# A change to a kernel

A Trainium2 kernel in Tile. Each change is traced through the code before it is run; then its result is given, and at the end why.

## The inputs

From the reference program:

~~~python
kernel_name = 'mk_conv_attn_hybrid_d2_conv_nchw128_231ba3'
~~~

The reference program's inputs, by name, type and shape:

~~~text
x: float32 [4, 128, 64, 64]
L0_conv_w1: float32 [64, 128]
L0_conv_b1: float32 [64]
L0_conv_a1: float32 []
L0_conv_w2: float32 [64, 128]
L0_conv_b2: float32 [64]
L0_conv_a2: float32 []
L0_conv_wa: float32 [128, 128]
L0_conv_ba: float32 [128]
L0_conv_aa: float32 []
L1_attn_Wq: float32 [128, 128]
L1_attn_Wk: float32 [128, 128]
L1_attn_Wv: float32 [128, 128]
L1_ffn_gate_w: float32 [64, 128]
L1_ffn_gate_b: float32 [64]
L1_ffn_weight1: float32 [64, 129, 512]
L1_ffn_weight2: float32 [64, 513, 128]
~~~

## The kernel

This version passes the check below. Parts that the changes do not touch are left out, as marked.

~~~python
from collections import deque
from contextlib import ExitStack
import concourse.bass as bass
import concourse.tile as tile
from concourse import mybir
from concourse.masks import make_identity
from concourse._compat import with_exitstack
F32 = mybir.dt.float32
AF = mybir.ActivationFunctionType
ALU = mybir.AluOpType
AX = mybir.AxisListType
PSUM = bass.MemoryType.PSUM
P = 128
BLK = 512
GN_EPS = 1e-5
LN_EPS = 1e-5
SCORE_COLS = {0: (slice(0, P),), 1: (slice(0, P // 2), slice(P // 2, P))}
@with_exitstack
def tile_unshifted(
    ctx: ExitStack, tc: tile.TileContext, a: dict, out: bass.AP, all_sum, all_inv, top_sum,
    top_inv, watch,
):
    nc = tc.nc
    x = a["x"]
    B, C, S = x.shape
    E, D1, H = a["weight1"].shape
    O = a["weight2"].shape[2]
    CR = a["w12T"].shape[1] // 2
    assert C == P and D1 == P + 1 and O == P and 2 * CR == P and 2 * E == P and B == 4
    NB = S // BLK
    NJ = S // P
    SUB = BLK // P
    NP = NJ // 2
    NG = NP // 2
    NHC = H // P
    GS = C // 32
    const = ctx.enter_context(tc.tile_pool(name="const", bufs=1))
    keep = ctx.enter_context(tc.tile_pool(name="keep", bufs=1))
    small = ctx.enter_context(tc.tile_pool(name="small", bufs=2))
    dram = ctx.enter_context(tc.tile_pool(name="dram", bufs=1, space=bass.MemoryType.DRAM))
    ps_sc = ctx.enter_context(tc.tile_pool(name="ps_sc", bufs=2, space=PSUM))
    ps_av = ctx.enter_context(tc.tile_pool(name="ps_av", bufs=1, space=PSUM))
    ps_ms = ctx.enter_context(tc.tile_pool(name="ps_ms", bufs=2, space=PSUM))
    seq = ctx.enter_context(tc.tile_pool(name="seq", bufs=2))
    ends = {name: ctx.enter_context(ExitStack()) for name in ("blk", "att", "prep")}
    pools = {
        name: ends[name].enter_context(tc.tile_pool(name=name, bufs=2, side=side))
        for name, side in (("blk", "right"), ("att", "right"), ("prep", "right"))
    }
    of_pool = {"q": "att", "xs": "prep", "xn": "prep", "ye": "prep", "te": "prep"}
    def sc_tile(name):
        return ps_sc.tile([P, 2, BLK], F32, tag="sc", name=name)
    def ms_tile(name):
        return ps_ms.tile([P, BLK], F32, tag="ms", name=name)
    def block_tile(tag, name, bufs=2):
        pool = pools[of_pool.get(tag, "blk")]
        return pool.tile([P, BLK], F32, tag=tag, name=name, bufs=bufs)
    def dram_tile(shape, name):
        return dram.tile(shape, F32, tag=name, name=name)
# ... lines 60 to 68 left out
    EG = 4
    packed = [dram_tile([P, 2, EG * H], f"wp_{g}") for g in range(E // EG)]
    e1 = [[dram_tile([CR, BLK], f"e1_{b}_{n}") for n in range(NB)] for b in range(B)]
    def load_block(tag, src, name, bufs):
        t = block_tile(tag, name, bufs)
        nc.sync.dma_start(out=t, in_=src)
        return t
    def x_of(b, n):
        return x[b][:, bass.ts(n, BLK)]
    first_x = seq.tile([P, S], F32, tag="v", name="first_x")
    for n in range(NB):
        part = bass.ts(n, BLK)
        (nc.sync, nc.scalar)[n % 2].dma_start(out=first_x[:, part], in_=x[0][:, part])
    def const_load(name, shape, src, queue=None):
        t = const.tile(shape, F32, tag=name, name=name)
        (queue or nc.scalar).dma_start(out=t, in_=src)
        return t
    w12 = const_load("w12", [P, 2 * CR], a["w12T"], nc.sync)
    b12 = const_load("b12", [P, 1], a["b12"], nc.sync)
    wqT = const_load("wqT_sb", [P, P], a["WqT"], nc.sync)
    wkT = const_load("wkT_sb", [P, P], a["WkT"], nc.sync)
    wv = const_load("wv_sb", [P, P], a["WvT"], nc.sync)
    a12 = const.tile([P, 1], F32, tag="a12", name="a12")
    for i, al in enumerate(("a1", "a2")):
        nc.scalar.dma_start(
            out=a12[i * CR : (i + 1) * CR, :], in_=a[al].partition_broadcast(CR)
        )
    wa = const_load("wa_sb", [P, C], a["waT"])
    ba = const_load("ba_sb", [P, C], a["ba"].partition_broadcast(P))
    aa = const_load("aa_sb", [P, 1], a["aa"].partition_broadcast(P))
    gate = const_load("gate", [P, E], a["gateT"], nc.sync)
    gate_b = const.tile([P, 1], F32, tag="gate_b", name="gate_b")
    w2b = const.tile([P, O], F32, tag="w2b", name="w2b")
    for h in range(2):
        half = slice(h * E, (h + 1) * E)
        nc.sync.dma_start(out=gate_b[half, :], in_=a["gate_b"])
        nc.sync.dma_start(out=w2b[half, :], in_=a["weight2"][:, H, :])
    ident = const.tile([P, P], F32, tag="ident", name="ident")
    make_identity(nc, ident)
    ones = const.tile([P, P], F32, tag="ones", name="ones")
    nc.gpsimd.memset(ones, 1.0)
    mhalf = const.tile([P, SUB], F32, tag="mhalf", name="mhalf")
    nc.gpsimd.memset(mhalf, -0.5)
    last = const.tile([P, P], F32, tag="last", name="last")
# ... lines 113 to 117 left out
    unfold = const.tile([P, P], F32, tag="unfold", name="unfold")
    nc.gpsimd.tensor_sub(unfold, ident, last)
    avg_g = const.tile([P, P], F32, tag="avg_g", name="avg_g")
    nc.gpsimd.memset(avg_g, 1.0 / GS)
    avg_g3 = avg_g.rearrange("p (g i) -> p g i", i=GS)
    nc.gpsimd.affine_select(
        out=avg_g3, in_=avg_g3, compare_op=ALU.is_ge, fill=0.0, base=0,
        pattern=[[-GS, C // GS], [0, GS]], channel_multiplier=1,
    )
    nc.gpsimd.affine_select(
        out=avg_g3, in_=avg_g3, compare_op=ALU.is_ge, fill=0.0, base=GS - 1,
        pattern=[[GS, C // GS], [0, GS]], channel_multiplier=-1,
    )
    def inv_sqrt(dst, var, eps, k, name):
        v = small.tile([P, SUB], F32, tag="iv", name=f"{name}_v")
        y = small.tile([P, SUB], F32, tag="iy", name=f"{name}_y")
        z = small.tile([P, SUB], F32, tag="iz", name=f"{name}_z")
        nc.vector.tensor_scalar(v[:, :k], var, eps, None, op0=ALU.add)
        nc.gpsimd.tensor_tensor(y[:, :k], v[:, :k], mhalf[:, :k], op=ALU.pow)
        nc.vector.tensor_mul(z[:, :k], y[:, :k], y[:, :k])
        nc.vector.tensor_mul(z[:, :k], z[:, :k], v[:, :k])
        nc.vector.tensor_scalar(z[:, :k], z[:, :k], -0.5, 1.5, op0=ALU.mult, op1=ALU.add)
        nc.vector.tensor_mul(dst, y[:, :k], z[:, :k])
    gn = {}
    def group_norm(b, first=None):
        st = small.tile([P, NB, 6], F32, tag="gn_st", name=f"gn_st{b}")
        def pair(i):
            if i == NB // 2:
                return []
            if first is not None:
                return [first[:, bass.ts(2 * i + h, BLK)] for h in range(2)]
            return [
                load_block("xs", x_of(b, 2 * i + h), f"g{b}_{2 * i + h}", 4) for h in range(2)
            ]
        coming = pair(0)
        yield
        for i in range(NB // 2):
            blocks, coming = coming, pair(i + 1)
            for h in range(2):
                nc.vector.bn_stats(out=st[:, 2 * i + h, :], in_=blocks[h])
            yield
        mv = small.tile([P, 2], F32, tag="gn_mv", name=f"gn_mv{b}")
        nc.vector.bn_aggr(out=mv, in_=st.rearrange("p n s -> p (n s)"))
        yield
        pm = ms_tile(f"gn_pm{b}")
        nc.tensor.matmul(pm[:, 0:1], lhsT=avg_g, rhs=mv[:, 0:1], start=True, stop=True)
        ab = const.tile([P, 2], F32, tag=f"gn{b}", name=f"gn{b}")
        nc.vector.tensor_copy(ab[:, 0:1], pm[:, 0:1])
        d = small.tile([P, 2], F32, tag="gn_d", name=f"gn_d{b}")
        nc.vector.tensor_sub(d[:, 0:1], mv[:, 0:1], ab[:, 0:1])
        nc.vector.scalar_tensor_tensor(
            d[:, 1:2], in0=d[:, 0:1], scalar=d[:, 0:1], in1=mv[:, 1:2], op0=ALU.mult, op1=ALU.add
        )
        yield
        pv = ms_tile(f"gn_pv{b}")
        nc.tensor.matmul(pv[:, 0:1], lhsT=avg_g, rhs=d[:, 1:2], start=True, stop=True)
        inv_sqrt(ab[:, 1:2], pv[:, 0:1], GN_EPS, 1, f"gn{b}")
        gn[b] = ab
        yield
    def prelu(outs, y, t, alpha):
        nc.vector.tensor_scalar(t, y, 0.0, alpha, op0=ALU.min, op1=ALU.mult)
        for o, part in outs:
            nc.vector.scalar_tensor_tensor(
                o, in0=part(y), scalar=0.0, in1=part(t), op0=ALU.max, op1=ALU.add
            )
    def normed(b, xb, name):
        xn = block_tile("xn", name)
        nc.vector.tensor_scalar(
            xn, xb, gn[b][:, 0:1], gn[b][:, 1:2], op0=ALU.subtract, op1=ALU.mult
        )
        return xn
    keys, values, queries, resid = {}, {}, {}, {}
    def spread_query(b, n, src):
        queries[b, 0, n] = q = block_tile("q", f"e1_{b}_{n}")
        for h in range(2):
            nc.sync.dma_start(out=q[h * CR : (h + 1) * CR, :], in_=src)
    def conv(b, whole=None, cols=(slice(0, P),)):
        kA = seq.tile([P, NP, P], F32, tag="k", name=f"e2_{b}")
        vT = seq.tile([P, NJ, C], F32, tag="v", name=f"asm{b}")
        keys[b, 0], values[b, 0] = kA, vT
        def block(n):
            if whole is None:
                return load_block("xs", x_of(b, n), f"ck{b}_{n}", 4)
            return whole[:, bass.ts(n, BLK)]
        xb = block(0)
        coming = normed(b, xb, f"xk{b}_0")
        xb = block(1)
        yield
        for n in range(NB):
            xn = coming
            pe = ms_tile(f"pe{b}_{n}")
            for part in cols:
                nc.tensor.matmul(pe[part, :], lhsT=w12[:, part], rhs=xn, start=True, stop=True)
            y, t = block_tile("ye", f"ye{b}_{n}"), block_tile("te", f"te{b}_{n}")
            nc.scalar.activation(y, pe, AF.Identity, bias=b12)
            places = [kA[h * CR : (h + 1) * CR, bass.ts(n, SUB // 2), :] for h in range(2)]
            def chunks(h):
                return lambda z: z[CR:, :].rearrange("c (p h t) -> c p h t", h=2, t=P)[:, :, h, :]
            if whole is not None and n == 0:
                queries[b, 0, n] = q = block_tile("q", f"e1_{b}_{n}")
                prelu(
                    [(q[:CR, :], lambda z: z[:CR, :])]
                    + [(places[h], chunks(h)) for h in range(2)],
                    y, t, a12,
                )
                nc.scalar.copy(q[CR:, :], q[:CR, :])
            else:
                prelu([(y, lambda z: z)], y, t, a12)
                for h in range(2):
                    nc.sync.dma_start(out=places[h], in_=chunks(h)(y))
                nc.sync.dma_start(out=e1[b][n], in_=y[:CR, :])
            if n + 1 < NB:
                coming = normed(b, xb, f"xk{b}_{n + 1}")
            yield
            pa = ms_tile(f"pa{b}_{n}")
            for s in range(SUB):
                for part in cols:
                    nc.tensor.matmul(
                        pa[part, bass.ts(s, P)], lhsT=xn[:, bass.ts(s, P)][:, part], rhs=wa,
                        start=True, stop=True,
                    )
            y2, t2 = block_tile("ye", f"ya{b}_{n}"), block_tile("te", f"ta{b}_{n}")
            y3 = y2.rearrange("p (s c) -> p s c", c=C)
            nc.vector.tensor_tensor(
                y3, pa.rearrange("p (s c) -> p s c", c=C),
                ba.unsqueeze(1).to_broadcast([P, SUB, C]), op=ALU.add,
            )
            prelu(
                [(vT[:, bass.ts(n, SUB), :], lambda z: z.rearrange("p (s c) -> p s c", c=C))],
                y2, t2, aa,
            )
            if n + 2 < NB:
                xb = block(n + 2)
            yield
            yield
    def conv_query(b, n):
        resid[b, 0, n] = load_block("xq", x_of(b, n), f"xq{b}_{n}", 4)
        if (b, 0, n) not in queries:
            spread_query(b, n, e1[b][n])
        yield
    SQ = 32
    def turn(src, t):
        nc.vector.transpose(t, src)
        for q in range(P // SQ):
            yield q, t[bass.ts(q, SQ), :].rearrange("i (s t j) -> i s t j", s=SUB, j=SQ)
    def turn_to_tokens(src, t, dst):
        d = dst.rearrange("(t i) s c -> i s t c", i=SQ)
        for q, part in turn(src, t):
            nc.sync.dma_start(out=d[:, :, :, bass.ts(q, SQ)], in_=part)
    def turn_to_channels(src, t, dst):
        d = dst.rearrange("(t i) (s q j) -> i s t q j", i=SQ, s=SUB, j=SQ)
        for q, part in turn(src, t):
            nc.sync.dma_start(out=d[:, :, :, q, :], in_=part)
    def norm_tokens(src, dst, name):
        nch = dst.shape[2]
        st = small.tile([P, SUB, 6], F32, tag="ln_st", name=f"{name}_st")
        mv = small.tile([P, SUB, 2], F32, tag="ln_mv", name=f"{name}_mv")
        rs = small.tile([P, SUB], F32, tag="ln_rs", name=f"{name}_rs")
        for s in range(SUB):
            nc.vector.bn_stats(out=st[:, s, :], in_=src[:, s, :])
        for s in range(SUB):
            nc.vector.bn_aggr(out=mv[:, s, :], in_=st[:, s, :])
        inv_sqrt(rs, mv[:, :, 1], LN_EPS, SUB, name)
        for s in range(SUB):
            nc.vector.tensor_scalar(
                dst[:, s, :], src[:, s, :nch], mv[:, s, 0:1], rs[:, s : s + 1],
                op0=ALU.subtract, op1=ALU.mult,
            )
    def to_channels(src, dst, name):
        pt = ms_tile(f"{name}_c")
        for s in range(SUB):
            nc.tensor.transpose(pt[:, bass.ts(s, P)], src[:, s, :], ident)
        nc.scalar.copy(dst, pt)
    def attn_keys(b):
        kA = seq.tile([P, S], F32, tag="k", name=f"t{b}")
        vT = seq.tile([P, NJ, C], F32, tag="v", name=f"tt{b}")
        keys[b, 1], values[b, 1] = kA, vT
        nc.gpsimd.memset(vT[:, :, C - 1 : C], 1.0)
        def load_keys(n):
            nc.sync.dma_start(out=kA[:, bass.ts(n, BLK)], in_=t1[b][n])
        def load_tokens_of(n):
            return load_block("xs", x1T[b][n].rearrange("p s c -> p (s c)"), f"ak{b}_{n}", 4)
# ... lines 300 to 318 left out
    HC = C // 2
    mixed = {}
    last_tokens = []
    def mix_values(b):
        vT = values[b, 1]
        mixed[b] = st = seq.tile([P, NP, 3, HC], F32, tag="mixed", name=f"mixed{b}", bufs=1)
# ... lines 325 to 335 left out
    wqk = const.tile([P, P], F32, tag="wqk", name="wqk")
    wvd = const.tile([P, C + 1], F32, tag="wvd", name="wvd")
    wsum = const.tile([P, C + 1], F32, tag="wsum", name="wsum")
    wtwo = const.tile([P, C + 1], F32, tag="wtwo", name="wtwo")
    def weights_qk():
# ... lines 341 to 354 left out
        nc.gpsimd.tensor_copy(wvd[:, C : C + 1], last[:, 0:1])
        lo, hi = slice(0, HC), slice(HC, C)
        for half in (lo, hi):
            nc.gpsimd.tensor_copy(wtwo[half, :], wvd[hi, :])
            nc.gpsimd.tensor_copy(wsum[half, :], wvd[lo, :])
        nc.gpsimd.tensor_add(wsum, wsum, wtwo)
        yield
    def attn_query(b, n):
        resid[b, 1, n] = load_block("xq", x1T[b][n].rearrange("p s c -> p (s c)"), f"xr{b}_{n}", 4)
        yield
        yield
        pq = ms_tile(f"pq{b}_{n}")
        for part in SCORE_COLS[1]:
            nc.tensor.matmul(
# ... lines 369 to 375 left out
    avs, sums = {}, {}
    before = []
    def products():
        if not before:
            return
        b, layer, n, g, pts = before.pop()
        if g == 0:
            avs[b, layer, n] = ps_av.tile([P, 2, BLK], F32, tag="av", name=f"av{b}_{layer}_{n}")
        (rows_products if layer == 0 else mixed_products)(b, n, g, pts)
        if g == NG - 1:
            after.append(finish(b, layer, n))
    def rows_products(b, n, g, pts):
        for i, pt in enumerate(pts):
            for h in range(2):
                j = 2 * (2 * g + i) + h
                for r in range(2):
                    rows = bass.ts(r, CR)
                    nc.tensor.matmul(
                        avs[b, 0, n][:, r, :], lhsT=values[b, 0][rows, j, :], rhs=pt[rows, h, :],
                        start=(j == 0), stop=(j == NJ - 1),
                    )
    HB = BLK // 2
    def mix(pt, name):
        tt = pools["att"].tile([P, 2, BLK], F32, tag="sx", name=name, bufs=4).rearrange(
            "p h (q t) -> p (h q) t", q=2
        )
        p4 = pt.rearrange("p h (q t) -> p h q t", q=2)
        nc.vector.tensor_sub(tt[:, 0:2, :], p4[:, :, 1, :], p4[:, 0, :, :])
        nc.vector.tensor_add(p4[:, 0, 1, :], tt[:, 1, :], p4[:, 0, 0, :])
        nc.vector.tensor_sub(tt[:, 2, :], p4[:, 1, 0, :], p4[:, 0, 1, :])
        return p4, tt
    def mixed_products(b, n, g, pts):
        av = avs[b, 1, n].rearrange("p k (s t) -> p k s t", s=2)
        v, st = values[b, 1], mixed[b]
        def mm(half, bank, slot, lhsT, rhs, first, final):
            nc.tensor.matmul(
                av[bass.ts(half, HC), bank, slot, :], lhsT=lhsT, rhs=rhs, start=first, stop=final,
                skip_group_check=True,
            )
# ... lines 415 to 418 left out
        for i, (p4, tt) in enumerate(pts):
            p = 2 * g + i
            first, final = p == 0, p == NP - 1
            mm(0, 0, 1, v[:, 2 * p + 1, :HC], p4[:, 1, 0, :], first, final)
            mm(1, 1, 0, st[:, p, 0, :], tt[:, 0, :], False, final)
            mm(0, 0, 0, v[:, 2 * p, HC:], p4[:, 1, 1, :], False, final)
            mm(1, 0, 0, st[:, p, 2, :], tt[:, 1, :], first, final)
            mm(0, 1, 0, st[:, p, 1, :], p4[:, 0, 1, :], False, final)
            mm(1, 0, 1, v[:, 2 * p + 1, HC:], tt[:, 2, :], False, final)
    def attention(b, layer):
        kA = keys[b, layer]
        nm = f"{b}_{layer}"
        scale = 1.0 if layer == 0 else 1.0 / C
        for n in range(NB):
            q = queries[b, layer, n]
            for g in range(NG):
                pss, pts = [], []
                for p in (2 * g, 2 * g + 1):
                    ps = sc_tile(f"ps{nm}_{n}_{p}")
                    for h in range(2):
                        if layer == 0:
                            rows = slice(h * CR, (h + 1) * CR)
                            key = kA[rows, p, :]
                        else:
                            rows = slice(0, P)
                            key = kA[:, bass.ts(2 * p + h, P)]
                        for part in SCORE_COLS[layer]:
                            nc.tensor.matmul(
                                ps[part, h, :], lhsT=key[:, part], rhs=q[rows, :],
                                start=True, stop=True,
                            )
                    pss.append(ps)
                for i, ps in enumerate(pss):
                    pt = pools["att"].tile(
# ... lines 453 to 462 left out
                elif g == 0:
                    sums[b, n] = pools["att"].tile(
                        [P, 2, BLK], F32, tag="sx", name=f"sacc{nm}_{n}", bufs=4
                    )
                    nc.vector.tensor_add(sums[b, n], pts[0], pts[1])
                else:
                    for pt in pts:
                        nc.vector.tensor_add(sums[b, n], sums[b, n], pt)
                yield n, g
    after = deque()
    M, cand = {}, {}
    def finish(b, layer, n):
        return (finish_conv if layer == 0 else finish_attn)(b, n)
    def finish_conv(b, n):
        nm = f"{b}_0_{n}"
# ... lines 478 to 485 left out
        t = block_tile("inv", f"st{nm}")
        red = small.tile([P, BLK // SQ], F32, tag="s_red", name=f"s_red{nm}")
        fold = small.tile([SQ, P // SQ, BLK // SQ], F32, tag="s_fold", name=f"s_fold{nm}")
        total = small.tile([SQ, BLK // SQ], F32, tag="s_tot", name=f"s_tot{nm}")
        rinv = small.tile([SQ, BLK // SQ], F32, tag="s_inv", name=f"s_inv{nm}")
        nc.vector.transpose(t, c1)
        nc.vector.tensor_reduce(
            red, t.rearrange("p (m k) -> p m k", k=SQ), axis=AX.X, op=ALU.add
        )
        yield
        for k in range(P // SQ):
            nc.scalar.copy(fold[:, k, :], red[bass.ts(k, SQ), :])
        yield
        nc.vector.tensor_reduce(
            total, fold.rearrange("i a m -> i m a"), axis=AX.X, op=ALU.add
        )
        nc.vector.reciprocal(rinv, total)
        nc.gpsimd.tensor_add(all_sum[:SQ, :], all_sum[:SQ, :], total)
        nc.gpsimd.tensor_add(all_inv[:SQ, :], all_inv[:SQ, :], rinv)
        nc.sync.dma_start(out=inv0[b][n].rearrange("(i m) -> i m", i=SQ), in_=rinv)
        yield
        rb = block_tile("inv", f"rb{nm}")
# ... lines 508 to 510 left out
        nc.gpsimd.tensor_mul(
            u.rearrange(by_place, i=SQ), u.rearrange(by_place, i=SQ),
            rb.rearrange("p (i m) -> p m i", i=SQ),
        )
        xp = block_tile("xp", f"xp{nm}")
# ... lines 516 to 518 left out
    def store_tokens(b, n, tb):
        rows = tokens[b][bass.ts(n, BLK), :].rearrange("(s p) c -> p s c", p=P)
        nc.sync.dma_start(out=rows, in_=tb)
    def finish_attn(b, n):
        nm = f"{b}_1_{n}"
        av = avs.pop((b, 1, n))
        u, c0, c1 = (block_tile(t, f"{t}{nm}") for t in ("u", "c0", "c1"))
        sw = block_tile("sw", f"sw{nm}", 1)
        lo, hi = slice(0, HC), slice(HC, C)
        direct, final = b == B - 1 and n >= NB - 2, b == B - 1 and n == NB - 1
        one, two = slice(0, HB), slice(HB, BLK)
        if final:
            nc.scalar.copy(c1, av[:, 1, :])
            nc.vector.tensor_copy(c0, av[:, 0, :])
            nc.scalar.copy(sw[lo, one], av[lo, 1, one])
            nc.vector.tensor_copy(sw[hi, one], av[hi, 0, one])
        else:
            nc.scalar.copy(c0, av[:, 0, :])
            nc.scalar.copy(c1, av[:, 1, :])
            nc.scalar.copy(sw[lo, :], av[hi, 1, :])
            nc.scalar.copy(sw[hi, :], av[lo, 1, :])
            nc.vector.tensor_add(c1, c1, sw)
            nc.vector.tensor_add(u[:, two], c1[:, one], c1[:, two])
            nc.vector.tensor_add(u[:, two], u[:, two], c0[:, one])
            nc.vector.tensor_add(u[:, one], c1[:, two], c0[:, two])
            nc.vector.tensor_add(u[hi, one], u[hi, one], c0[hi, one])
            nc.vector.tensor_add(u[hi, one], u[hi, one], sw[hi, one])
        yield
        xq = resid.pop((b, 1, n)).rearrange("p (s c) -> p s c", c=C)
        xT = xq if final else block_tile("inv", f"xT{nm}").rearrange("p (s c) -> p s c", c=C)
        for k, (s0, ns) in enumerate(((2, 2), (0, 2)) if final else ((0, 3), (3, 1))):
            pv = ms_tile(f"pv{nm}_{k}")[:, : ns * (C + 1)].rearrange("p (s c) -> p s c", c=C + 1)
            for s in range(ns):
                if final:
                    t = bass.ts(s, P)
                    ts = slice(HB + s * P, HB + (s + 1) * P)
                    parts = (
                        ((c1[:, ts], wsum), (c1[:, t], wsum), (c0[:, t], wvd)) if s0
                        else ((c1[:, ts], wsum), (c0[:, ts], wvd), (sw[:, t], wtwo))
                    )
                    for i, (lhsT, rhs) in enumerate(parts):
# ... lines 560 to 563 left out
                for h in range(2):
# ... lines 565 to 568 left out
                    )
            i = slice((b * NB + n) * SUB + s0, (b * NB + n) * SUB + s0 + ns)
            nc.vector.reciprocal(top_inv[:, i], pv[:, :, C])
            for s in range(ns):
                nc.vector.scalar_tensor_tensor(
                    xT[:, s0 + s, :], in0=pv[:, s, :C],
                    scalar=top_inv[:, i.start + s : i.start + s + 1], in1=xq[:, s0 + s, :],
                    op0=ALU.mult, op1=ALU.add,
                )
            nc.vector.tensor_copy(top_sum[:, i], pv[:, :, C])
            if final:
                keep_busy(FILL[1 + k], f"busy_b{k}")
        yield
        tb = pools["blk"].tile([P, SUB, C], F32, tag="tb", name=f"tb{nm}")
        tg = block_tile("c1", f"tg{nm}")
        if direct:
            norm_tokens(xT, tb, f"l2_{b}_{n}")
            if not final:
                store_tokens(b, n, tb)
            xp = block_tile("xp", f"xp{nm}")
            to_channels(xT, xp, f"x2_{b}_{n}")
            nc.scalar.dma_start(out=x2[b][:, bass.ts(n, BLK)], in_=xp)
            if final:
                keep_busy(FILL[3], "busy_c")
            yield
            if final:
                last_tokens.append(tb)
                for h, copy in enumerate((nc.scalar.copy, nc.vector.tensor_copy)):
                    pt = ms_tile(f"l2_{b}_{n}_{h}")[:, :HB]
                    for s in range(SUB // 2):
                        nc.tensor.transpose(
                            pt[:, bass.ts(s, P)], tb[:, h * SUB // 2 + s, :], ident
                        )
                    copy(tg[:, bass.ts(h, HB)], pt)
            else:
                to_channels(tb, tg, f"l2_{b}_{n}")
        else:
            turn_to_channels(
                xT.rearrange("p s c -> p (s c)"), block_tile("xp", f"xt{nm}"),
# ... lines 608 to 621 left out
        if n == 0:
            if b % 2 == 0:
                M[b // 2] = keep.tile([P, S], F32, tag="M", name=f"M{b // 2}")
            cand[b] = small.tile([P, NB, 8], F32, tag="cand", name=f"cand{b}")
        hs = slice((b % 2) * E, (b % 2 + 1) * E)
        pg = ms_tile(f"pg{b}_{n}")
        m = M[b // 2][hs, bass.ts(n, BLK)]
        for h in range(2):
            part = slice(h * E, (h + 1) * E)
            nc.tensor.matmul(
                pg[part, :HB], lhsT=gate, rhs=tg[:, bass.ts(h, HB)], start=True, stop=True
            )
        for h in range(2):
            part = slice(h * E, (h + 1) * E)
            if final and h == 1:
                nc.vector.tensor_scalar(
                    m[:, bass.ts(h, HB)], pg[part, :HB], gate_b[part, :], None, op0=ALU.add
                )
            else:
                nc.scalar.activation(
                    m[:, bass.ts(h, HB)], pg[part, :HB], AF.Identity, bias=gate_b[part, :]
                )
        nc.vector.max(out=cand[b][hs, n, :], in_=m)
        if b == B - 1 and n == NB - 2:
            after.append(early_route(b))
    PAD = 32
    pooled = keep.tile([P, E, B], F32, tag="pooled", name="pooled")
    twin = const.tile([P, E], F32, tag="twin", name="twin")
    nc.gpsimd.tensor_add(twin, ident[:, :E], ident[:, E:])
    inv_tot = keep.tile([P, B // 2], F32, tag="inv_tot", name="inv_tot")
    KH = 4
    def half_of(b):
        return slice((b % 2) * E, (b % 2 + 1) * E)
    def small_tile(tag, b, width, dtype=F32, bufs=2):
        return small.tile([P, width], dtype, tag=tag, name=f"{tag}{b}", bufs=bufs)
    def places(b):
        hs = half_of(b)
        top, neg = small_tile("r_top", b, 8), small_tile("r_neg", b, 1)
        at = small_tile("r_at", b, 8, mybir.dt.uint32)
        nc.vector.max(out=top[hs, :], in_=cand[b][hs].rearrange("p n k -> p (n k)"))
        nc.vector.tensor_scalar(neg[hs, :], top[hs, 0:1], -1.0, None, op0=ALU.mult)
        nc.vector.max_index(out=at[hs, :], in_max=top[hs, :], in_values=M[b // 2][hs, :])
        return top, neg, at
    def gather(b, at, got, count=S):
        rows = small_tile("r_rows", b, KH, mybir.dt.uint32)
        for h in range(2):
            nc.vector.tensor_copy(rows[h * E : (h + 1) * E, :], at[half_of(b), bass.ts(h, KH)])
        for k in range(KH):
            nc.gpsimd.indirect_dma_start(
                out=got[:, bass.ts(k, C)], out_offset=None, in_=tokens[b][:count, :],
                in_offset=bass.IndirectOffsetOnAxis(ap=rows[:, k : k + 1], axis=0),
            )
    def replace(b, top, z):
        return nc.vector.match_replace(
            out=z, in_to_replace=top[half_of(b), :], in_values=M[b // 2][half_of(b), :],
            imm_value=-3.0e38,
        )
    def weights_of(b, top, neg, tot):
        hs = half_of(b)
        w8, wgt = small_tile("r_w8", b, 8), small_tile("r_wgt", b, KH)
        nc.scalar.activation(w8[hs, :], top[hs, :], AF.Exp, bias=neg[hs, :])
        inv = inv_tot[hs, b // 2 : b // 2 + 1]
        nc.vector.reciprocal(inv, tot[hs, 0:1])
        for h in range(2):
            nc.vector.tensor_scalar(
                wgt[h * E : (h + 1) * E, :], w8[hs, bass.ts(h, KH)], inv, None, op0=ALU.mult
            )
        return wgt
    def weigh(got, wgt, halves):
        nc.vector.tensor_scalar(halves, got[:, :C], wgt[:, 0:1], None, op0=ALU.mult)
        for k in range(1, KH):
            nc.vector.scalar_tensor_tensor(
                halves, in0=got[:, bass.ts(k, C)], scalar=wgt[:, k : k + 1], in1=halves,
                op0=ALU.mult, op1=ALU.add,
            )
    def pool_halves(b, halves, dst):
        pq = ms_tile(f"pool{b}")
        nc.tensor.matmul(pq[:, :E], lhsT=halves, rhs=twin, start=True, stop=True)
        nc.vector.tensor_copy(dst[:, :, b], pq[:, :E])
    QUARTERS = [bass.ts(i, S // 4) for i in range(4)]
    def route(b, gap=0):
# ... lines 703 to 705 left out
        top, neg, at = places(b)
        yield from idle(1 + gap)
        z = seq.tile([P, S], F32, tag="k", name=f"z{b}")[hs, :]
        replace(b, top, z)
# ... lines 710 to 712 left out
        for i, part in enumerate(QUARTERS):
# ... lines 714 to 716 left out
            if i % 2 == 1:
                yield
        nc.vector.tensor_reduce(tot[hs, 0:1], tot[hs, :], axis=AX.X, op=ALU.add)
        wgt = weights_of(b, top, neg, tot)
        halves = block_tile("c1", f"halves{b}")[:, :C]
# ... lines 722 to 725 left out
        for i, part in enumerate(QUARTERS):
# ... lines 727 to 733 left out
    def early_route(b):
# ... lines 735 to 737 left out
        at, tot = small_tile("r_at", b, 8, mybir.dt.uint32), small_tile("e_tot", b, NB)
        nc.vector.max(out=top[hs, :], in_=cand[b][hs, : NB - 1].rearrange("p n k -> p (n k)"))
        nc.vector.tensor_scalar(neg[hs, :], top[hs, 0:1], -1.0, None, op0=ALU.mult)
        nc.vector.max_index(out=at[hs, :], in_max=top[hs, :], in_values=m)
        yield
# ... lines 743 to 753 left out
        nc.vector.tensor_reduce(
            tot[hs, NB - 1 : NB], tot[hs, : NB - 1], axis=AX.X, op=ALU.add
        )
        early[b] = top[hs, 0:1], tot[hs, NB - 1 : NB], got
    LOW, HIGH = -3.0e38, 3.0e38
    def last_route(b, dst):
# ... lines 760 to 762 left out
        tokens_b = last_tokens.pop()
        both = cand[b][hs, NB - 2 :, :].rearrange("p n k -> p (n k)")
        top, neg = small_tile("r_top", b, 8), small_tile("r_neg", b, 1)
        tot, scale = small_tile("r_tot", b, 4), small_tile("r_scale", b, 1)
# ... lines 767 to 769 left out
        z = block_tile("u", f"zl{b}")[hs, :]
        nc.vector.max(out=top[hs, :], in_=both)
        nc.vector.tensor_scalar(neg[hs, :], top[hs, 0:1], -1.0, None, op0=ALU.mult)
        nc.scalar.activation(exps, block, AF.Exp, bias=neg[hs, :], accum_out=tot[hs, 1:2])
        nc.scalar.activation(scale[hs, :], early_max, AF.Exp, bias=neg[hs, :])
        nc.scalar.activation(w8[hs, :], both[:, :8], AF.Exp, bias=neg[hs, :])
        nc.vector.match_replace(
            out=rest[hs, :], in_to_replace=top[hs, :], in_values=both, imm_value=LOW
        )
        nc.vector.tensor_tensor(find[hs, :], rest[hs, 8:], both[:, 8:], op=ALU.is_ge)
        nc.vector.tensor_scalar(
            find[hs, :], find[hs, :], 2.0, -1.0, op0=ALU.mult, op1=ALU.add
        )
        nc.vector.scalar_tensor_tensor(
# ... lines 784 to 827 left out
        for part in QUARTERS:
# ... lines 829 to 834 left out
    def pack_weights():
        for e in range(E):
            g, j = divmod(e, EG)
            nc.sync.dma_start(
                out=packed[g][:, 0, bass.ts(j, H)], in_=a["weight1"][e, 0 : D1 - 1, :]
            )
            yield
            nc.sync.dma_start(
                out=packed[g][:, 1, bass.ts(j, NHC * O)].rearrange("p (c o) -> p c o", c=NHC),
                in_=a["weight2"][e, 0:H, :].rearrange("(p c) o -> p c o", c=NHC),
            )
            yield
    FILL = (3, 0, 3, 11, 25)
    FIRST_FILL = (14, 2, 5)
    def keep_busy(k, name):
        t = sc_tile(name)
        for i in range(k):
            tc.keep_in_program_order(
                nc.tensor.matmul(t[:, i % 2, :P], lhsT=ident, rhs=ident, start=True, stop=True)
            )
    def run(gen):
        for _ in gen:
            pass
    def step_after():
        while after:
            try:
                next(after[0])
                return
            except StopIteration:
                after.popleft()
    def idle(k):
        for _ in range(k):
            yield
    def done_after(gen, more=0):
        yield from idle(NG + 1 + more)
        yield from gen
    def chain(*gens):
        for g in gens:
            yield from g
    def query(b, layer, n):
        return conv_query(b, n) if layer == 0 else attn_query(b, n)
# ... lines 876 to 898 left out
    w1bT = const.tile([P, NHC, E], F32, tag="w1bT", name="w1bT")
# ... lines 900 to 925 left out
    place_of, whole, pieces = {}, {}, {}
    def place(i, t):
        if len(t.shape) == 3:
            t = t.rearrange("p j c -> p (j c)")
        whole[i] = t
        for h in range(2):
            pieces[i, h] = [(0, EG, t[:, bass.ts(h, EG * H)])]
    def new_place(i, pool, tag):
        place(i, pool.tile([P, 2 * EG * H], F32, tag=tag, name=f"w{i}"))
    def piece(i, h, t, g):
        t = t.rearrange("p k c -> p (k c)") if len(t.shape) == 3 else t
        got = pieces.setdefault((i, h), [])
        j = sum(k for _, k, _ in got)
        got.append((j, t.shape[1] // H, t))
        load_piece(g, h, got[-1])
    def load_piece(g, h, p):
        j, k, t = p
        nc.sync.dma_start(out=t, in_=packed[g][:, h, j * H : (j + k) * H])
    def load(g, i, h):
        place_of[g, h] = i
        for p in pieces[i, h]:
            load_piece(g, h, p)
    def weights_at(g, h, e):
        for j, k, t in pieces[place_of[g, h], h]:
            if j <= e < j + k:
                return t[:, (e - j) * H : (e - j + 1) * H]
    def att_tile(tag, bufs, name):
        return pools["att"].tile([P, 2, BLK], F32, tag=tag, name=name, bufs=bufs)
    place_of.update(((i, h), i) for i in range(9) for h in range(2))
    place_of[9, 0] = 9
    def first_weights():
# ... lines 957 to 968 left out
        piece(8, 0, extra.tile([P, 2, BLK], F32, tag="w8", name="w8_0"), 8)
# ... lines 970 to 990 left out
    stage(0, 0, chain(group_norm(1), conv(1)), (1, 0), ahead=first_conv, pace=(4, 3))
    packing = pack_weights()
    stage(1, 0, chain(group_norm(2), attn_keys(0), mix_values(0)), (0, 1))
    stage(0, 1, chain(group_norm(3), conv(2, cols=SCORE_COLS[1])), (2, 0), skip=1)
    stage(2, 0, chain(done_after(route(0)), attn_keys(1), mix_values(1)), (1, 1))
    stage(1, 1, conv(3, cols=SCORE_COLS[1]), (3, 0), skip=1)
# ... lines 997 to 999 left out
    extra = ctx.enter_context(tc.tile_pool(name="extra", bufs=1, reuse_waits="tile"))
# ... lines 1001 to 1014 left out
    mixed_place = seq.tile([P, 6 * BLK], F32, tag="mixed", name="mixed_place", bufs=1)
# ... lines 1016 to 1033 left out
    pht = ps_av.tile([P, 2, BLK], F32, tag="av", name="pht")
    hps, hTs, pos = {}, {}, {}
    def first_product(g):
        ph = ms_tile(f"ph{g}")
        for j in range(EG):
            nc.tensor.matmul(
                ph[bass.ts(j, PAD), :], lhsT=pooledT[:, g * EG + j, :],
                rhs=weights_at(g, 0, j), start=True, stop=True,
            )
        hps[g] = hp = block_tile("c0", f"hp{g}")
        nc.vector.tensor_copy(hp, ph)
# ... lines 1045 to 1078 left out
    def by_expert(q, osb):
        pt = ms_tile(f"pot{q}")
        for k in range(EG):
            nc.tensor.transpose(pt[:, bass.ts(k, P)], osb[:, k, :], ident)
        nc.vector.tensor_copy(
            outT[:, :, bass.ts(q, EG * EG)].rearrange("p b (k j) -> p k j b", j=EG),
            pt.rearrange("p (k j b) -> p k j b", k=EG, j=EG)[:, :, :, 0:B],
        )
# ... lines 1087 to 1107 left out
    WIDE = 2 * BLK
    HS = S // 2
# ... lines 1110 to 1120 left out
    for i in range(B // 2):
# ... lines 1122 to 1125 left out
        oe = small.tile([P, O], F32, tag="oe", name=f"oe{i}")
# ... lines 1127 to 1147 left out
def tile_general(ctx: ExitStack, tc: tile.TileContext, a: dict, out: bass.AP):
    nc = tc.nc
    x = a["x"]
    B, C, S = x.shape
    E, D1, H = a["weight1"].shape
    O = a["weight2"].shape[2]
    CR = a["w12T"].shape[1] // 2
    assert C == P and D1 == P + 1 and O == P and 2 * CR == P and 2 * E == P
    NB = S // BLK
    NJ = S // P
    SUB = BLK // P
    NP = NJ // 2
    NHC = H // P
    const = ctx.enter_context(tc.tile_pool(name="const", bufs=1))
    keep = ctx.enter_context(tc.tile_pool(name="keep", bufs=1))
    tmp = ctx.enter_context(tc.tile_pool(name="tmp", bufs=2))
    small = ctx.enter_context(tc.tile_pool(name="small", bufs=2))
    ps_sc = ctx.enter_context(tc.tile_pool(name="ps_sc", bufs=2, space=PSUM))
    ps_av = ctx.enter_context(tc.tile_pool(name="ps_av", bufs=2, space=PSUM))
    ps_ms = ctx.enter_context(tc.tile_pool(name="ps_ms", bufs=2, space=PSUM))
    def sc_tile(name):
        return ps_sc.tile([P, 2, BLK], F32, tag="sc", name=name)
    def ms_tile(name):
        return ps_ms.tile([P, BLK], F32, tag="ms", name=name)
    X = []
    for b in range(B):
        t = keep.tile([P, S], F32, tag=f"x{b}", name=f"x{b}")
# ... lines 1175 to 1178 left out
    def const_load(name, shape, src):
        t = const.tile(shape, F32, tag=name, name=name)
        nc.scalar.dma_start(out=t, in_=src)
        return t
    w12 = const_load("w12_sb", [P, P], a["w12T"])
    wa = const_load("wa_sb", [P, C], a["waT"])
# ... lines 1185 to 1190 left out
    a12 = const.tile([P, 1], F32, tag="a12", name="a12")
    gate = const.tile([P, 2, E], F32, tag="gate", name="gate")
    gate_b = const.tile([P, 1], F32, tag="gate_b", name="gate_b")
    w2b = const.tile([P, O], F32, tag="w2b", name="w2b")
# ... lines 1195 to 1203 left out
    ident = const.tile([P, P], F32, tag="ident", name="ident")
    make_identity(nc, ident)
    ones = const.tile([P, P], F32, tag="ones", name="ones")
    nc.gpsimd.memset(ones, 1.0)
    avg_c = const.tile([P, P], F32, tag="avg_c", name="avg_c")
    nc.gpsimd.memset(avg_c, 1.0 / C)
    eps = const.tile([P, 1], F32, tag="eps", name="eps")
    nc.gpsimd.memset(eps, LN_EPS)
    gn_eps = const.tile([P, 1], F32, tag="gn_eps", name="gn_eps")
    nc.gpsimd.memset(gn_eps, GN_EPS)
    G = 32
    GS = C // G
    avg_g = const.tile([P, P], F32, tag="avg_g", name="avg_g")
# ... lines 1217 to 1226 left out
    w1bT = const.tile([P, E, NHC], F32, tag="w1bT", name="w1bT")
# ... lines 1228 to 1233 left out
    M = [keep.tile([P, S], F32, tag=f"m{i}", name=f"m{i}") for i in range((B + 1) // 2)]
    pooledT = keep.tile([P, E, B], F32, tag="pooledT", name="pooledT")
    def group_norm(b):
        st = small.tile([P, NB, 6], F32, tag="gn_st", name=f"gn_st{b}")
        for n in range(NB):
            nc.vector.bn_stats(out=st[:, n, :], in_=X[b][:, bass.ts(n, BLK)])
        mv = small.tile([P, 2], F32, tag="gn_mv", name=f"gn_mv{b}")
# ... lines 1241 to 1243 left out
        ab = const.tile([P, 2], F32, tag=f"gn{b}", name=f"gn{b}")
        nc.vector.tensor_copy(ab[:, 0:1], pm[:, 0:1])
        d = small.tile([P, 2], F32, tag="gn_d", name=f"gn_d{b}")
# ... lines 1247 to 1252 left out
        sd = small.tile([P, 1], F32, tag="gn_sd", name=f"gn_sd{b}")
# ... lines 1254 to 1256 left out
    def layer_norm(b, n, name):
# ... lines 1258 to 1260 left out
        xc = tmp.tile([P, BLK], F32, tag="xc", name=f"{name}_xc")
        nc.vector.tensor_sub(xc, xb, pm)
        sq = tmp.tile([P, BLK], F32, tag="sq", name=f"{name}_sq")
# ... lines 1264 to 1266 left out
        sd = tmp.tile([P, BLK], F32, tag="sd", name=f"{name}_sd")
# ... lines 1268 to 1271 left out
    def attention(b, layer, qA, kA, vT, K, scale, row):
        K2 = K + 1 if row else K
        mx, shifts, avs, sums, pts = {}, {}, {}, {}, {}
        nm = f"{b}_{layer}"
        def max_unit(n, u):
            ic, jb = divmod(u, NP // SUB)
            if u == 0:
                mx[n] = small.tile([P, SUB, NP // SUB], F32, tag="mx", name=f"mx{nm}_{n}")
# ... lines 1280 to 1288 left out
        def shift(n):
            neg = small.tile([P, SUB], F32, tag="neg", name=f"neg{nm}_{n}")
            nc.vector.tensor_reduce(neg, mx[n], axis=AX.X, op=ALU.max, negate=True)
            pb = ms_tile(f"pb{nm}_{n}")
            for ic in range(SUB):
                dg = small.tile([P, P], F32, tag="dg", name=f"dg{nm}_{n}_{ic}")
# ... lines 1295 to 1298 left out
            else:
                shifts[n] = tmp.tile([P, BLK], F32, tag="mb", name=f"mb{nm}_{n}")
                nc.scalar.copy(shifts[n], pb)
        def prob_unit(n, p):
# ... lines 1303 to 1310 left out
            pt = tmp.tile([P, 2, BLK], F32, tag="pt", name=f"pt{nm}_{n}_{p}", bufs=3)
# ... lines 1312 to 1318 left out
            if p == 1:
                sums[n] = tmp.tile([P, 2, BLK], F32, tag="sacc", name=f"sacc{nm}_{n}")
# ... lines 1321 to 1323 left out
        def av_unit(n, p):
            if p == 0:
                avs[n] = ps_av.tile([P, BLK], F32, tag="av", name=f"av{nm}_{n}")
            for h in range(2):
                nc.tensor.matmul(
                    avs[n], lhsT=vT[:, 2 * p + h, :], rhs=pts[n, p][:, h, :],
                    start=(p == 0 and h == 0), stop=(p == NP - 1 and h == 1),
                )
        def finish(n):
            pd = ms_tile(f"pd{nm}_{n}")
            for h in range(2):
                nc.tensor.matmul(pd, lhsT=ones, rhs=sums[n][:, h, :], start=(h == 0), stop=(h == 1))
            r = tmp.tile([P, BLK], F32, tag="fin", name=f"fin{nm}_{n}")
            nc.vector.reciprocal(r, pd)
            nc.vector.tensor_mul(r, avs[n], r)
            xb = X[b][:, bass.ts(n, BLK)]
            nc.vector.tensor_add(xb, xb, r)
# ... lines 1341 to 1354 left out
    def prelu(outs, y, t, alpha):
        nc.vector.tensor_scalar(t, y, 0.0, alpha, op0=ALU.min, op1=ALU.mult)
        for o, part in outs:
            nc.vector.scalar_tensor_tensor(
                o, in0=part(y), scalar=0.0, in1=part(t), op0=ALU.max, op1=ALU.add
            )
    def conv_projections(b, gn, qA, kA, vT):
        nc.vector.memset(kA[CR : CR + 1, :], 1.0)
        for n in range(NB):
            cols = bass.ts(n, BLK)
            xn = tmp.tile([P, BLK], F32, tag="xc", name=f"xn{b}_{n}")
# ... lines 1366 to 1370 left out
            y = tmp.tile([P, BLK], F32, tag="sd", name=f"ye{b}_{n}")
            t = tmp.tile([P, BLK], F32, tag="sq", name=f"te{b}_{n}")
# ... lines 1373 to 1382 left out
            y2 = tmp.tile([P, SUB, C], F32, tag="sd", name=f"ya{b}_{n}")
            t2 = tmp.tile([P, SUB, C], F32, tag="sq", name=f"ta{b}_{n}")
# ... lines 1385 to 1389 left out
    def attn_projections(b, qA, kA, vT):
        for n in range(NB):
# ... lines 1392 to 1398 left out
            pv = ps_av.tile([P, BLK], F32, tag="av", name=f"pv{b}_{n}")
# ... lines 1400 to 1406 left out
    def route(b, zt, mT, tok):
        hs = slice((b % 2) * E, (b % 2 + 1) * E)
        m = M[b // 2][hs, :]
        for n in range(NB):
            cols = bass.ts(n, BLK)
            t = layer_norm(b, n, f"ln2_{b}_{n}")
            pg = ps_av.tile([P, BLK], F32, tag="av", name=f"pg{b}_{n}")
# ... lines 1414 to 1421 left out
        neg = small.tile([P, 1], F32, tag="r_neg", name=f"r_neg{b}")
        tot = small.tile([P, 1], F32, tag="r_tot", name=f"r_tot{b}")
        top = small.tile([P, 8], F32, tag="r_top", name=f"r_top{b}")
# ... lines 1425 to 1432 left out
        per = BLK // E
# ... lines 1434 to 1440 left out
        pp = ps_av.tile([P, BLK], F32, tag="av", name=f"pp{b}")
# ... lines 1442 to 1446 left out
    gn = {0: group_norm(0)}
    with tc.tile_pool(name="seq", bufs=1) as seq:
        def seq_tile(tag, name):
            return seq.tile([P, S], F32, tag=tag, name=name)
# ... lines 1451 to 1465 left out
    EG = 4
    outT = keep.tile([P, B, E], F32, tag="outT", name="outT")
    with tc.tile_pool(name="wts", bufs=3) as wts:
        po = ps_av.tile([P, E * B], F32, tag="av", name="po")
        for g in range(E // EG):
            e0 = g * EG
            w1 = wts.tile([P, EG, H], F32, tag="w1", name=f"w1_{g}")
# ... lines 1473 to 1475 left out
            w2 = wts.tile([P, EG, NHC, O], F32, tag="w2", name=f"w2_{g}")
# ... lines 1477 to 1491 left out
            hb = small.tile([P, EG * NHC, B], F32, tag="hb", name=f"hb{g}")
            bias = w1bT[:, e0 : e0 + EG, :].rearrange("p e h -> p (e h)").unsqueeze(2)
            nc.vector.tensor_tensor(hb, ph4, bias.to_broadcast([P, EG * NHC, B]), op=ALU.add)
            hT = small.tile([P, EG * NHC, B], F32, tag="hT", name=f"hT{g}")
# ... lines 1496 to 1507 left out
        for i in range((B + 1) // 2):
# ... lines 1509 to 1512 left out
            oe = small.tile([P, O], F32, tag="oe", name=f"oe{i}")
            nc.vector.tensor_add(oe, pe[:, :O], w2b)
            for h in range(2):
                b = 2 * i + h
                hs = slice(h * E, (h + 1) * E)
                for n in range(0, NB, 2):
# ... lines 1519 to 1525 left out
                    y = tmp.tile([P, 2 * BLK], F32, tag="pt", name=f"y{b}_{n}", bufs=3)
                    nc.vector.tensor_add(y, X[b][:, cols], px.rearrange("p k c -> p (k c)"))
                    nc.sync.dma_start(out=out[b][:, cols], in_=y)
SAFE_SUM = 1e30
SAFE_INV = 1e25
SAFE_RATIO = 256.0
@with_exitstack
def tile_conv_attn_hybrid(ctx: ExitStack, tc: tile.TileContext, a: dict, out: bass.AP):
    nc = tc.nc
    guard = ctx.enter_context(tc.tile_pool(name="guard", bufs=1))
    all_sum = guard.tile([P, BLK // 32], F32, tag="all_sum", name="all_sum")
    all_inv = guard.tile([P, BLK // 32], F32, tag="all_inv", name="all_inv")
    nc.gpsimd.memset(all_sum, 0.0)
    nc.gpsimd.memset(all_inv, 0.0)
    top_sum = guard.tile([P, P], F32, tag="top_sum", name="top_sum")
    top_inv = guard.tile([P, P], F32, tag="top_inv", name="top_inv")
    nc.gpsimd.memset(top_sum, 0.0)
    nc.gpsimd.memset(top_inv, 0.0)
    count = guard.tile([1, 1], mybir.dt.int32, tag="count", name="count")
    ok = guard.tile([P, 4], F32, tag="ok", name="ok")
    def watch(layer, pc=None):
# ... lines 1547 to 1554 left out
        if pc is not None:
            ones = guard.tile([P, 1], F32, tag="ones_g", name="ones_g")
# ... lines 1557 to 1572 left out
def kernel(**inputs):
# ... lines 1574 to 1597 left out
    for name, v in laid.items():
        v = np.ascontiguousarray(v)
        arrays[f"in_{name}_dram"] = v
        args[name] = nc.dram_tensor(
            f"in_{name}_dram", v.shape, mybir.dt.from_np(v.dtype), kind="ExternalInput"
        ).ap()
    out = nc.dram_tensor("out_dram", (n, c, h * w), F32, kind="ExternalOutput").ap()
# ... lines 1605 to 1609 left out
~~~

## The check

Each version is built for the chip and then run in the instruction-level simulator with its race detector on. The run must end, and the outputs must be finite and agree with the reference within bounds. A version can fail by a data race, a semaphore race, a deadlock, NaN or inf, wrong values, a read of memory that it has not written, or a refusal by the build. The simulator fills memory that was never written with NaN and refuses most reads of bytes that still belong to an earlier tile. Tile gives a tile its slot at its first write; tiles of one tag take their slots in the order in which the code first writes them, while other ready work may be reordered; a deadlock over slots is found when the kernel is built. The race detector takes semaphore waits and drains, with what follows from them, as order. Queue order serves between TensorE's matmuls and transposes, except in the row-tile case below; on another engine it does not order a compute instruction's write after an earlier compute instruction's read, whatever the distance. It also counts as data races, when nothing orders them, two engines on one PSUM bank and 32-partition quadrant, reads included; two matmuls from different row tiles of one tiling mode into one bank and quadrant; and two Pool instructions in which different Q7 cores both read or both write the same 16 partitions, the cores being counted from each operand's start partition. A wait on an engine's compute instruction covers its earlier compute instructions. Most reads of SBUF or PSUM bytes last written under another tensor's name are refused, padding included.

## Change 1, to the kernel above

~~~diff
--- before.py
+++ after.py
@@ -128,6 +128,7 @@
         out=avg_g3, in_=avg_g3, compare_op=ALU.is_ge, fill=0.0, base=GS - 1,
         pattern=[[GS, C // GS], [0, GS]], channel_multiplier=-1,
     )
+    SQ = 32
     def inv_sqrt(dst, var, eps, k, name):
         v = small.tile([P, SUB], F32, tag="iv", name=f"{name}_v")
         y = small.tile([P, SUB], F32, tag="iy", name=f"{name}_y")
@@ -159,9 +160,12 @@
         mv = small.tile([P, 2], F32, tag="gn_mv", name=f"gn_mv{b}")
         nc.vector.bn_aggr(out=mv, in_=st.rearrange("p n s -> p (n s)"))
         yield
+        ab = const.tile([P, 2], F32, tag=f"gn{b}", name=f"gn{b}")
+        if first is None:
+            yield from group_norm_turned(b, mv, ab)
+            return
         pm = ms_tile(f"gn_pm{b}")
         nc.tensor.matmul(pm[:, 0:1], lhsT=avg_g, rhs=mv[:, 0:1], start=True, stop=True)
-        ab = const.tile([P, 2], F32, tag=f"gn{b}", name=f"gn{b}")
         nc.vector.tensor_copy(ab[:, 0:1], pm[:, 0:1])
         d = small.tile([P, 2], F32, tag="gn_d", name=f"gn_d{b}")
         nc.vector.tensor_sub(d[:, 0:1], mv[:, 0:1], ab[:, 0:1])
@@ -172,6 +176,36 @@
         pv = ms_tile(f"gn_pv{b}")
         nc.tensor.matmul(pv[:, 0:1], lhsT=avg_g, rhs=d[:, 1:2], start=True, stop=True)
         inv_sqrt(ab[:, 1:2], pv[:, 0:1], GN_EPS, 1, f"gn{b}")
+        gn[b] = ab
+        yield
+    def group_means(src, name):
+        t, m, back = (
+            small.tile([P, SQ], F32, tag=f"gn_{i}", name=f"gn_{i}{name}") for i in "tmb"
+        )
+        nc.vector.transpose(t, src)
+        nc.vector.tensor_reduce(
+            m[:, : SQ // GS], t.rearrange("p (g i) -> p g i", i=GS), axis=AX.X, op=ALU.add
+        )
+        nc.vector.tensor_scalar(
+            t.rearrange("p (g i) -> p g i", i=GS),
+            m[:, : SQ // GS].unsqueeze(2).to_broadcast([P, SQ // GS, GS]), 1.0 / GS, None,
+            op0=ALU.mult,
+        )
+        nc.vector.transpose(back, t)
+        return back
+    def group_norm_turned(b, mv, ab):
+        wide = small.tile([P, SQ], F32, tag="gn_w", name=f"gn_w{b}", bufs=1)
+        d = small.tile([P, 2], F32, tag="gn_d", name=f"gn_d{b}")
+        nc.vector.memset(wide, 0.0)
+        nc.vector.tensor_copy(wide[:, 0:2], mv)
+        means = group_means(wide, f"a{b}")
+        nc.vector.tensor_copy(ab, means[:, 0:2])
+        yield
+        nc.vector.tensor_sub(d[:, 0:1], mv[:, 0:1], ab[:, 0:1])
+        nc.vector.tensor_mul(wide[:, 0:1], d[:, 0:1], d[:, 0:1])
+        means = group_means(wide, f"b{b}")
+        nc.vector.tensor_add(d[:, 1:2], ab[:, 1:2], means[:, 0:1])
+        inv_sqrt(ab[:, 1:2], d[:, 1:2], GN_EPS, 1, f"gn{b}")
         gn[b] = ab
         yield
     def prelu(outs, y, t, alpha):
@@ -191,7 +225,7 @@
         queries[b, 0, n] = q = block_tile("q", f"e1_{b}_{n}")
         for h in range(2):
             nc.sync.dma_start(out=q[h * CR : (h + 1) * CR, :], in_=src)
-    def conv(b, whole=None, cols=(slice(0, P),)):
+    def conv(b, whole=None, cols=None):
         kA = seq.tile([P, NP, P], F32, tag="k", name=f"e2_{b}")
         vT = seq.tile([P, NJ, C], F32, tag="v", name=f"asm{b}")
         keys[b, 0], values[b, 0] = kA, vT
@@ -206,8 +240,12 @@
         for n in range(NB):
             xn = coming
             pe = ms_tile(f"pe{b}_{n}")
-            for part in cols:
-                nc.tensor.matmul(pe[part, :], lhsT=w12[:, part], rhs=xn, start=True, stop=True)
+            if cols:
+                for part in cols:
+                    nc.tensor.matmul(pe[part, :], lhsT=w12[:, part], rhs=xn, start=True, stop=True)
+            else:
+                pa = ms_tile(f"pa{b}_{n}")
+                both_in_rows(xn, pe, pa)
             y, t = block_tile("ye", f"ye{b}_{n}"), block_tile("te", f"te{b}_{n}")
             nc.scalar.activation(y, pe, AF.Identity, bias=b12)
             places = [kA[h * CR : (h + 1) * CR, bass.ts(n, SUB // 2), :] for h in range(2)]
@@ -229,8 +267,9 @@
             if n + 1 < NB:
                 coming = normed(b, xb, f"xk{b}_{n + 1}")
             yield
-            pa = ms_tile(f"pa{b}_{n}")
-            for s in range(SUB):
+            if cols:
+                pa = ms_tile(f"pa{b}_{n}")
+            for s in range(SUB if cols else 0):
                 for part in cols:
                     nc.tensor.matmul(
                         pa[part, bass.ts(s, P)], lhsT=xn[:, bass.ts(s, P)][:, part], rhs=wa,
@@ -250,12 +289,29 @@
                 xb = block(n + 2)
             yield
             yield
+    def both_in_rows(xn, pe, pa):
+        lo, hi = slice(0, CR), slice(CR, P)
+        def to_pe(rows, s, first, final):
+            nc.tensor.matmul(
+                pe[:, bass.ts(s, P)], lhsT=w12[rows, :], rhs=xn[rows, bass.ts(s, P)],
+                start=first and s == 0, stop=final, skip_group_check=True,
+            )
+        def to_pa(rows, s, first, final):
+            nc.tensor.matmul(
+                pa[:, bass.ts(s, P)], lhsT=xn[rows, bass.ts(s, P)], rhs=wa[rows, :],
+                start=first and s == 0, stop=final, skip_group_check=True,
+            )
+        for s in range(SUB):
+            to_pe(lo, s, True, False)
+            to_pa(hi, s, True, False)
+        for s in range(SUB):
+            to_pe(hi, s, False, True)
+            to_pa(lo, s, False, True)
     def conv_query(b, n):
         resid[b, 0, n] = load_block("xq", x_of(b, n), f"xq{b}_{n}", 4)
         if (b, 0, n) not in queries:
             spread_query(b, n, e1[b][n])
         yield
-    SQ = 32
     def turn(src, t):
         nc.vector.transpose(t, src)
         for q in range(P // SQ):
@@ -492,7 +548,6 @@
         nc.vector.tensor_reduce(
             red, t.rearrange("p (m k) -> p m k", k=SQ), axis=AX.X, op=ALU.add
         )
-        yield
         for k in range(P // SQ):
             nc.scalar.copy(fold[:, k, :], red[bass.ts(k, SQ), :])
         yield
~~~

### Trace

1. The diff, hunk by hunk.
- `SQ = 32` moves above `inv_sqrt`; the old definition is deleted. Name only.
- `group_norm`: `ab` is created earlier; with `first is None` it goes to `group_norm_turned` and skips the "ms" tiles `gn_pm`, `gn_pv`.
- New `group_means`, `group_norm_turned`: VectorE only, except for the GpSimd `pow` inside `inv_sqrt`; `small` tags gn_t, gn_m, gn_b (2 slots each), gn_w (1 slot), each [128, 32] fp32.
- `conv`: the default of `cols` becomes None; then `pe` and `pa` (tag "ms", 2 slots) are both created and filled by `both_in_rows` before the first yield.
- `both_in_rows`: K=64 matmuls, rows 0:64 and 64:128, into `pe` and `pa`.
- `finish_conv`: one `yield` removed between the reduce into `red` and the copies into `fold`.

2. Are the bytes read in `group_means` written first? `nc.vector.memset(wide, 0.0)` covers all 32 columns before `tensor_copy(wide[:, 0:2], mv)`. `transpose(t, src)` writes all of `t`. The reduce writes `m[:, :8]` (GS = 128 // 32 = 4, SQ // GS = 8), and only `m[:, :8]` is read. `tensor_scalar` rewrites `t` whole, and `back` is written whole. All operands are fp32 in SBUF and start at partition 0. No unwritten byte is read.

3. Is the arithmetic right? The VectorE transpose works on 32×32 blocks: t[32q+j, i] = wide[32q+i, j]. Partition 32q then holds the means of channels 32q..32q+31 and partition 32q+1 their variances. Groups of 4 adjacent channels lie inside one block. After reduce, scale by 1/4 and transpose back, `means[c, 0]` is the group mean and `means[c, 1]` the group average of the variances. The second call averages d² in column 0, and `d[:, 1:2] = ab[:, 1:2] + means[:, 0:1]` equals the old avg(d² + var). The values match.

4. Slots in `small`. Call "a" takes one slot of gn_t, gn_m, gn_b; its `back` is last read by `tensor_copy(ab, means[:, 0:2])`, so call "b" finds a slot. `wide` with `bufs=1` is last read by the transpose of call "b"; group_norm(1), (2), (3) sit in successive stages, so the next `memset` waits only on an earlier VectorE read. Growth is 7 × 128 B = 896 B per partition; the SBUF total cannot be formed from the printed lines.

5. Which calls take the new matmul path? `stage(0, 0, chain(group_norm(1), conv(1)), ...)` passes no `cols`, so conv(1) runs `both_in_rows` for every n. conv(2) and conv(3) pass `SCORE_COLS[1]` and keep the old code. The call of conv(0) and the body of `stage` are left out.

6. Accumulation flags in `both_in_rows`, SUB = 4. For `pe`: s=0 of the lo pass has `start=first and s == 0` true, which clears the bits of the whole bank on all four quadrants and writes columns 0:128. s=1..3 have start false, find clear bits and overwrite columns 128:256 up to 384:512. The hi pass, start false throughout, finds set bits and adds. `pa` is the same with hi first; it is a separate live tile, so its start clears another bank. This is the idiom of one first flag per bank with disjoint columns, and the sums over 128 rows are complete. Row slices of lhsT and rhs start on the same partition in each call (0 or 64).

7. Slots of "ms". `pe` is first written before `pa`; both are live, which takes both slots. `pe` is freed by `nc.scalar.activation(y, pe, ...)` in the same step. `pa` now lives across one yield, until `tensor_tensor(y3, pa..., ba...)`. Could a cycle form? A tile created by other work during that yield takes the slot of `pe`; a second one could wait for `pa`, whose reader needs a "ye" slot for `y2`, held at most by `y` and the previous `y2`, both released by `prelu` and DMAs that need no "ms" slot. The printed lines show no cycle; the interleaving lies in `stage`, which is left out.

8. Row tiles and banks. The issue order on TensorE is:
- first loop: pe←lo s0, pa←hi s0, pe←lo s1, pa←hi s1, pe←lo s2, pa←hi s2, pe←lo s3, pa←hi s3;
- second loop: pe←hi s0, pa←lo s0, ... pe←hi s3, pa←lo s3.
Every one has K=64 and a 128-column stationary operand, so all share one tiling mode, and each writes all four quadrants. In the first loop row tile 0 writes only the bank of `pe` and row tile 64 only the bank of `pa`. In the second loop the roles swap: `to_pe(hi, s, False, True)` writes the bank of `pe` from row tile 64, and `to_pa(lo, s, False, True)` writes the bank of `pa` from row tile 0.

9. Does anything order the swap? `pe←hi s0` follows `pe←lo s3` with one matmul between them; `pa←lo s0` follows `pa←hi s3` likewise. Both operands, `xn`, `w12` and `wa`, were already awaited at the first matmuls, so no data dependency brings a wait or drain at that point. Tile gives two TensorE instructions queue order only. The check accepts queue order between TensorE instructions except across row tiles, and counts two matmuls from different row tiles of one mode into one bank and quadrant as a race. The Trainium skill, "PSUM — Partial Sum Buffer", states that different row tiles may not access one bank at the same time, that software must synchronise them, and that the collision was measured. `skip_group_check=True` concerns the accumulation group and adds no wait. The intervening matmul is in the other row tile and is no wait either.

10. Comparison with `rows_products`: there `avs[b, 0, n][:, r, :]` gives row tile r its own bank r throughout, and the layer 0 scores use `ps[part, h, :]` with rows h. No bank there ever receives both row tiles within one tile. `both_in_rows` has no such separation: each bank gets lo and hi. The conflict occurs at n=0, at a middle block and at the last block of every conv without `cols`.

11. The removed `yield` in `finish_conv`. `nc.scalar.copy(fold[:, k, :], red[...])` still depends on the reduce through Tile's tracking; no wait is lost, and `finish_conv` ends one step sooner, which does not narrow the margin of `done_after`. The group norm keeps its count of yields after `bn_aggr` nearly unchanged (two in the turned path, two in the old), and `chain` runs each later `group_norm` to its end before the generator behind it, so `gn[b]` is set before `conv` or later stages read it.

12. Weighing. Steps 2 to 6 and 11 close. A refusal for space or for the broadcast operand, and a slot cycle on "ms", are possible but not shown. The unordered row-tile writes of step 9 into the banks of `pe` and `pa` are there on every schedule, from the first block of the first conv without `cols`. The forecast is a data race, a PSUM bank conflict between the lo and hi matmuls of `both_in_rows`.

Verdict before the run: it fails with a data race (chance of passing: 14 in 100).

### Result

The version failed with a data race.

~~~text
PsumBankConflict: PSUM bank conflict (core 0): PE WRITE(pe0_0_456) and the earlier PE WRITE(pe0_0_456) both use PSUM bank 6, partitions 0-31, and nothing orders them: the earlier instruction is PE instruction #34 and engine PE is only synchronized with PE instructions through #20. PSUM collision: two Tensor Engine matmuls from different row tiles (stationary operands at SBUF partitions 0 and 64, tiling mode 64x128) write the same PSUM bank quadrant (partitions 0-127 and 0-127) without ordering. The PE array runs different row tiles of one tiling mode concurrently; on trn2 this is NRT error 1004 (PSUM_COLLISION) at 4 or more fp32 columns per matmul and silently wrong sums at 1-2 columns.
Prior Instruction I-464 :  PE Matmult out=[dt.float32@pe0_0_456_set+384:[[512, 128], [1, 128]]] in=[dt.float32@xk0_0_454_set+384:[[512, 64], [1, 128]], dt.float32@w12_324_set:[[128, 64], [1, 128]]] start_tensor_calc=False stop_tensor_calc=False tile_size=(64, 128) tile_position=(0, 0) 
Current Instruction I-466 :  PE Matmult out=[dt.float32@pe0_0_456_set:[[512, 128], [1, 128]]] in=[dt.float32@xk0_0_454_set+32768:[[512, 64], [1, 128]], dt.float32@w12_324_set+8192:[[128, 64], [1, 128]]] start_tensor_calc=False stop_tensor_calc=True tile_size=(64, 128) tile_position=(64, 0) 
~~~

## Trying a fix

Steps 8 and 9 found this: instruction I-464 is `to_pe(lo, 3, ...)` from row tile (0, 0), and I-466 is `to_pe(hi, 0, ...)` from (64, 0), both into `pe0_0` in bank 6. Each row tile needs its own bank; `pa` has the mirrored slip.

~~~diff
--- before.py
+++ after.py
@@ -245,8 +245,10 @@
                     nc.tensor.matmul(pe[part, :], lhsT=w12[:, part], rhs=xn, start=True, stop=True)
             else:
-                pa = ms_tile(f"pa{b}_{n}")
-                both_in_rows(xn, pe, pa)
+                pe_hi = ms_tile(f"pe_hi{b}_{n}")
+                pe_in_rows(xn, (pe, pe_hi))
             y, t = block_tile("ye", f"ye{b}_{n}"), block_tile("te", f"te{b}_{n}")
             nc.scalar.activation(y, pe, AF.Identity, bias=b12)
+            if not cols:
+                nc.vector.tensor_add(y, y, pe_hi)
             places = [kA[h * CR : (h + 1) * CR, bass.ts(n, SUB // 2), :] for h in range(2)]
             def chunks(h):
@@ -268,6 +270,8 @@
                 coming = normed(b, xb, f"xk{b}_{n + 1}")
             yield
-            if cols:
-                pa = ms_tile(f"pa{b}_{n}")
+            pa = ms_tile(f"pa{b}_{n}")
+            if not cols:
+                pa_hi = ms_tile(f"pa_hi{b}_{n}")
+                pa_in_rows(xn, (pa, pa_hi))
             for s in range(SUB if cols else 0):
                 for part in cols:
@@ -282,4 +286,6 @@
                 ba.unsqueeze(1).to_broadcast([P, SUB, C]), op=ALU.add,
             )
+            if not cols:
+                nc.vector.tensor_add(y2, y2, pa_hi)
             prelu(
                 [(vT[:, bass.ts(n, SUB), :], lambda z: z.rearrange("p (s c) -> p s c", c=C))],
@@ -290,22 +296,16 @@
             yield
             yield
-    def both_in_rows(xn, pe, pa):
-        lo, hi = slice(0, CR), slice(CR, P)
-        def to_pe(rows, s, first, final):
-            nc.tensor.matmul(
-                pe[:, bass.ts(s, P)], lhsT=w12[rows, :], rhs=xn[rows, bass.ts(s, P)],
-                start=first and s == 0, stop=final, skip_group_check=True,
-            )
-        def to_pa(rows, s, first, final):
-            nc.tensor.matmul(
-                pa[:, bass.ts(s, P)], lhsT=xn[rows, bass.ts(s, P)], rhs=wa[rows, :],
-                start=first and s == 0, stop=final, skip_group_check=True,
-            )
+    def pe_in_rows(xn, halves):
+        for r, dst in enumerate(halves):
+            rows = bass.ts(r, CR)
+            nc.tensor.matmul(dst, lhsT=w12[rows, :], rhs=xn[rows, :], start=True, stop=True)
+    def pa_in_rows(xn, halves):
         for s in range(SUB):
-            to_pe(lo, s, True, False)
-            to_pa(hi, s, True, False)
-        for s in range(SUB):
-            to_pe(hi, s, False, True)
-            to_pa(lo, s, False, True)
+            for r, dst in enumerate(halves):
+                rows = bass.ts(r, CR)
+                nc.tensor.matmul(
+                    dst[:, bass.ts(s, P)], lhsT=xn[rows, bass.ts(s, P)], rhs=wa[rows, :],
+                    start=True, stop=True,
+                )
     def conv_query(b, n):
         resid[b, 0, n] = load_block("xq", x_of(b, n), f"xq{b}_{n}", 4)
~~~

Each "ms" tile now receives one row tile, and a reused slot waits for its previous reader. The two K=64 partial sums are added on the way out, with one PSUM input per VectorE instruction. Both "ms" slots are taken for a moment, but no tile is held across a yield, so a slot cycle looks unlikely. A different rounding order and faults hidden behind the first one, as in the turned group norm, remain the risk. Chance of passing: 83 in 100.

The patched version passed the check.

The run confirms that one bank per row tile clears the race, with values within bounds; the patched version was not run on a chip. It cures the fault, in the bank of `pa` as well. It gives up the early fill of `pa`, the pairing of `pe` with `pa` and the adding inside PSUM, at the price of two VectorE adds per block of a conv without `cols`. Neither half of the patch was tested alone. A bank for each row tile is not the only cure: a wait between the two row tiles in one bank would meet the rule too (not tried).

## Why change 1 failed

The deciding rule stands in the check and in the Trainium skill, "PSUM — Partial Sum Buffer": different row tiles of one tiling mode may not use one bank and quadrant at once, and software must order them, disjoint columns included. A chip could meet the collision too wherever the two overlap in time (not run). Before the change, each of these matmuls took all 128 rows of `w12`, `xn` and `wa`, so there were no separate row tiles to order.

The trace in hindsight. Step 9 decided it. Step 11 miscounts the yields after `bn_aggr`: "two in the turned path, two in the old"; each path has three, counting the shared one directly after `bn_aggr`. Its remark on the margin of `done_after`, and the slot argument of step 7, rested on the left-out `stage`. The tile name in the message settles the doubt of step 5: conv(0) also runs without `cols`. The failing version had already been built, which settles its space, its broadcast operand and its "ms" slots. The patched version keeps the turned group norm and the removed `yield`, so these pass the build and the simulator; it no longer holds `pa` across a yield.

To carry over. When a change splits a contraction into matmuls on separate row tiles, list for each PSUM bank which row tiles write it. A bank and quadrant that receives two row tiles of one tiling mode needs a wait or a drain, or an order that follows from one, between them, even at disjoint columns and with another matmul in between.
